# A change to a kernel

A Trainium2 kernel in raw Bass. Each change is traced through the code before it is run; then its result is given, and at the end why.

## The inputs

From the reference program:

~~~python
kernel_name = 'mk_gnn_preln_d4_gnn_r32_98f1df'
~~~

The reference program's inputs, by name, type and shape:

~~~text
x: float32 [50000, 64]
src: int32 [50000]
dst: int32 [50000]
edge_attr_64: float32 [50000, 64]
edge_weight: float32 [50000]
edge_weight1: float32 [50000, 1]
L0_gnn_W_f: float32 [192, 64]
L0_gnn_b_f: float32 [64]
L0_gnn_W_s: float32 [192, 64]
L0_gnn_b_s: float32 [64]
L1_gnn_W1: float32 [129, 64]
L1_gnn_b1: float32 [64]
L1_gnn_W2: float32 [64, 64]
L1_gnn_b2: float32 [64]
L2_gnn_W1l: float32 [64, 320]
L2_gnn_b1l: float32 [320]
L2_gnn_W1r: float32 [64, 320]
L2_gnn_b1r: float32 [320]
L2_gnn_att1: float32 [5, 64]
L2_gnn_bias1: float32 [64]
L2_gnn_W2l: float32 [64, 320]
L2_gnn_b2l: float32 [320]
L2_gnn_W2r: float32 [64, 320]
L2_gnn_b2r: float32 [320]
L2_gnn_att2: float32 [5, 64]
L2_gnn_bias2: float32 [64]
L2_gnn_Wfc: float32 [64, 64]
L2_gnn_bfc: float32 [64]
L3_gnn_W: float32 [64, 64]
L3_gnn_b: float32 [64]
L3_gnn_gamma: float32 [64]
L3_gnn_beta: float32 [64]
~~~

## The kernel

This version passes the check below. Parts that the changes do not touch are left out, as marked.

~~~python
from contextlib import ExitStack
import concourse.bass as bass
from concourse import mybir
F32 = mybir.dt.float32
BF16 = mybir.dt.bfloat16
I32 = mybir.dt.int32
ALU = mybir.AluOpType
ACT = mybir.ActivationFunctionType
AX = mybir.AxisListType
ds = bass.ds
P = 128
N = 50000
E = 50000
C = 64
# ... lines 15 to 19 left out
BLK = 4
PAIRS = TILES // (2 * BLK)
WIN = 2
NB = TILES // BLK
UN = 4
RINGS = 4
# ... lines 26 to 30 left out
GRP = 14
# ... lines 32 to 50 left out
class Phase(ExitStack):
    def __init__(self, nc):
        super().__init__()
        self.nc, self.sems = nc, []
    def sem(self, name):
        self.sems.append(self.nc.alloc_semaphore(name))
        return self.sems[-1]
# ... lines 58 to 62 left out
def wide(ap, axis, n):
    ap = ap.unsqueeze(axis)
    shape = list(ap.shape)
    shape[axis] = n
    return ap.broadcast_to(shape)
# ... lines 68 to 72 left out
def need(eng, sem, count):
    if not (isinstance(count, int) and count <= 0):
        eng.wait_ge(sem, count)
class Chain:
    def __init__(self, eng, sem):
        self.eng, self.sem, self.n = eng, sem, 0
    def __call__(self, ins):
        self.n += 1
        ins.then_inc(self.sem, 1)
        self.eng.wait_ge(self.sem, self.n)
def build(nc, io, out):
    top = ExitStack()
    with top:
        def sb(name, shape, dt=F32, ctx=top):
            return ctx.enter_context(nc.sbuf_tensor(name, shape, dt))
# ... lines 88 to 104 left out
        rel = sb("rel", [P, TILES])
# ... lines 106 to 115 left out
        ident = sb("ident", [P, P])
        iota_n = sb("iota_n", [P, WIN * P])
        iota_b = sb("iota_b", [P, TILES])
        iota_p = sb("iota_p", [P, WIN])
        ones = sb("ones", [P, P])
        eps = sb("eps", [P, 1])
# ... lines 122 to 129 stand in the diff
        w1b = sb("w1b", [P, P])
        b1b = sb("b1b", [P, C])
        wl = [sb(f"wl{g}", [P, HC]) for g in range(2)]
# ... lines 133 to 139 left out
        bfc = sb("bfc", [P, C])
# ... lines 141 to 166 left out
def setup(nc, io, S):
    acc, acc3, ident, ones, iota_n, iota_b = (S[k] for k in ("acc", "acc3", "ident", "ones", "iota_n", "iota_b"))
    dstf, rel, src_i, dst_i, gate = (S[k] for k in ("dstf", "rel", "src_i", "dst_i", "gate"))
    lo_i, extra_i, extra_n, extra_lo, eps, dst_d = (S[k] for k in ("lo_i", "extra_i", "extra_n", "extra_lo", "eps", "dst_d"))
    first_i, ahead, far_i = (S[k] for k in ("first_i", "ahead", "far_i"))
    with Phase(nc) as ctx:
        def sb(name, shape, dt=F32):
            return ctx.enter_context(nc.sbuf_tensor(name, shape, dt))
        def sem(name):
            return ctx.sem((name))
# ... lines 177 to 181 left out
        lo, hi, more, upto, base, wide_one, far_upto = (sb(n, [1, TILES]) for n in ("lo", "hi", "more", "upto", "base", "wide_one", "far_upto"))
# ... lines 183 to 186 left out
        step = sb("step", [P, EXTRA])
# ... lines 188 to 192 left out
        turned = [ctx.enter_context(nc.psum_tensor(f"turned{k}", [P, TILES], F32)) for k in range(3)]
# ... lines 194 to 211 left out
        b0, cut, whole = sb("b0", [3, 2 * C]), sb("cut", [3, 3, 2 * C]), sb("whole", [3, 2 * C])
        cut_b = sb("cut_b", [3, 2 * C], BF16)
# ... lines 214 to 234 left out
        for g in range(2):
# ... lines 236 to 247 left out
            for s, side in enumerate("lr"):
                bias = w[f"L2_gnn_b{n}{side}"]
# ... lines 250 to 254 left out
            att = w[f"L2_gnn_att{n}"]
# ... lines 256 to 282 left out
        with nc.Block() as block:
# ... lines 284 to 320 left out
            def _(pool):
# ... lines 322 to 330 left out
                nc.gpsimd.memset(ident[:, :], 0.0).then_inc(s_pool, 1)
# ... lines 332 to 335 left out
            def _(dve):
# ... lines 337 to 348 left out
                    chain(nc.vector.memset(S["wcat"][g][0:C, :, :], 0.0))
                chain(nc.vector.memset(S["w3"][:, :], 0.0))
                chain(nc.vector.memset(S["wfc"][:, :], 0.0))
# ... lines 352 to 357 stand in the diff
                                      rows_i[:, :].rearrange("t l c e -> t (l c e)")).then_inc(s_rows, 1)
                dve.wait_ge(s_turned, 1)
                chain(nc.vector.tensor_copy(src_i[:, :], turned[0][:, :]))
# ... lines 361 to 372 left out
                chain(nc.vector.tensor_tensor(wide_one[:, :], ends[:, :], clipped[0:1, :], ALU.subtract))
# ... lines 374 to 416 left out
                chain(nc.vector.tensor_scalar(step[:, :], step[:, :], 1.0, float(WIN), ALU.add, ALU.mult))
                chain(nc.vector.tensor_tensor(step[:, :], step[:, :], counted[:, 1, :], ALU.add))
                chain(nc.vector.tensor_copy(clipped[:, 0:1], lo_all[:, 0:1]))
                chain(nc.vector.tensor_scalar(step[:, :], step[:, :], clipped[:, 0:1], float(TILES - 1), ALU.add, ALU.min))
                chain(nc.vector.tensor_copy(extra_i[:, 1, :], step[0:1, :]))
                chain(nc.vector.tensor_scalar(extra_lo[:, :], step[:, :], float(P), None, ALU.mult))
                chain(nc.vector.scalar_tensor_tensor(out=rel[:, :], in0=lo_all[:, :], scalar=-float(P), in1=dstf[:, :],
                                                     op0=ALU.mult, op1=ALU.add))
                chain(nc.vector.tensor_tensor(ahead[:, :], dstf[:, :], turned[0][:, :], ALU.subtract))
                dve.sem_inc(s_rel, 1)
                dve.wait_ge(s_weights, 16 * len(weights))
                for i in range(3):
                    chain(nc.vector.tensor_copy(cut_b[:, :], b0[:, :]))
                    chain(nc.vector.tensor_copy(cut[:, i, :], cut_b[:, :]))
                    chain(nc.vector.tensor_tensor(b0[:, :], b0[:, :], cut[:, i, :], ALU.subtract))
                chain(nc.vector.tensor_scalar(whole[:, :], cut[:, 0, :], ident[0:3, 0:1], None, ALU.mult))
# ... lines 433 to 439 stand in the diff
                for g in range(2):
                    chain(nc.vector.tensor_reduce(bl_sum[g][:, :], bl_row[g][:, :].rearrange("p (h c) -> p c h", h=H), AX.X, ALU.add))
                    chain(nc.vector.scalar_tensor_tensor(out=S["gbias"][g][:, :], in0=bl_sum[g][:, :], scalar=1.0 / H, in1=S["gbias"][g][:, :],
                                                         op0=ALU.mult, op1=ALU.add))
                for g in range(2):
# ... lines 445 to 452 left out
                    for to, of in ((0, 0), (2, 8), (4, 2), (6, 4), (8, 6)):
                        chain(nc.vector.tensor_reduce(S["acat"][g][:, NQ, to:to + 2], heads[:, of:of + 2, :], AX.X, ALU.add))
# ... lines 455 to 461 left out
            def _(pe):
# ... lines 463 to 470 left out
                nc.tensor.matmul(ends[:, :], ident[:, P - 1:P], clipped[:, :], start=True, stop=True).then_inc(s_ends, 1)
# ... lines 472 to 488 left out
                for c in range(4):
                    tr = nc.tensor.transpose(rel_rows[:, c, :], ahead[:, c * CT:(c + 1) * CT], ident[:, :])
                tr.then_inc(s_ends, 1)
def node_pass(nc, S, layer):
    acc3, x_d, eps, deg_out = (S[k] for k in ("acc3", "x_d", "eps", "deg_out"))
    h_d = S["h_d"][0:TILES * P, :]
    G, DEEP = TILES // GRP, 4
    TWO = 2 if layer == 3 else DEEP
    SUMS_ON_ACT = layer in (1, 2)
    with Phase(nc) as ctx:
        def sem(name):
            return ctx.sem((f"{name}{layer}"))
        def sb(name, shape, deep=DEEP):
            return [ctx.enter_context(nc.sbuf_tensor(f"{name}{layer}_{k}", shape, F32)) for k in range(deep)]
        mean, var, rstd = sb("mean", [P, GRP]), sb("var", [P, GRP]), sb("rstd", [P, GRP])
        xc, sq, h = (sb(n, [P, GRP, C]) for n in ("xc", "sq", "h"))
        if layer == 3:
            xs, hd = sb("xs", [P, GRP, C], TWO), sb("hd", [P, GRP, C], TWO)
            dsc = ctx.enter_context(nc.sbuf_tensor(f"dsc{layer}", [P, TILES], F32))
        n_sum, n_mean, n_cent, n_sq, n_var, n_std, n_inv, n_h, n_add, n_dg, n_rec = (
# ... lines 509 to 519 left out
        with nc.Block() as block:
# ... lines 521 to 585 left out
            def _(act):
# ... lines 587 to 589 left out
                def square(g):
                    act.wait_ge(n_cent, g + 1)
                    need(act, n_var, g - DEEP + 1)
                    if SUMS_ON_ACT:
                        k = g % DEEP
                        need(act, n_std, g - DEEP + 1)
                        for b in range(GRP):
                            ins = nc.scalar.activation(sq[k][:, b, :], xc[k][:, b, :], ACT.Square, accum_out=var[k][:, b:b + 1])
                        ins.then_inc(n_var, 1)
                    else:
                        nc.scalar.activation(sq[g % DEEP][:, :, :], xc[g % DEEP][:, :, :], ACT.Square).then_inc(n_sq, 1)
                def root(g):
                    act.wait_ge(n_var, g + 1)
                    need(act, n_h, g - DEEP + 1)
                    nc.scalar.activation(rstd[g % DEEP][:, :], var[g % DEEP][:, :], ACT.Sqrt, bias=eps[:, 0:1], scale=1.0 / C).then_inc(n_std, 1)
                def by_degree(g):
# ... lines 606 to 609 left out
                    for b in range(GRP):
                        ins = nc.scalar.activation(hd[g % TWO][:, b, :], h[k][:, b, :], ACT.Copy, scale=dsc[:, g * GRP + b:g * GRP + b + 1])
                    ins.then_inc(n_dg, 1)
# ... lines 613 to 637 left out
def node_tables(nc, S):
    acc3, eps, ident, wab = (S[k] for k in ("acc3", "eps", "ident", "w1ab"))
    G, DEEP, TWO = TILES // GRP, 4, 2
    PARTS = ((0, 4), (4, 3))
    with Phase(nc) as ctx:
        name = "t1"
        def sem(n):
            return ctx.sem(f"{n}_{name}")
# ... lines 646 to 652 stand in the diff
        n_sum, n_mean, n_cent, n_sq, n_var, n_std, n_inv, n_h, n_turn, n_hT, n_prod, n_ab = (
            sem(n) for n in ("n_sum", "n_mean", "n_cent", "n_sq", "n_var", "n_std", "n_inv", "n_h", "n_turn", "n_hT", "n_prod", "n_ab"))
        n_out = [sem(f"n_out_{k}") for k in range(TWO)]
        rows = [S[t][0:TILES * P, :].rearrange("(g b p) c -> g p b c", p=P, b=GRP) for t in ("h_d", "g_d")]
        def bc(v):
            return wide(v[:, :], 2, C)
        def tiles(g):
            return slice(g * GRP, (g + 1) * GRP)
        with nc.Block() as block:
            @block.vector
            def _(dve):
                def add_up(g):
                    need(dve, n_cent, g - DEEP + 1)
                    nc.vector.tensor_reduce(mean[g % DEEP][:, :], acc3[:, tiles(g), :], AX.X, ALU.add).then_inc(n_sum, 1)
                def take_mean(g):
                    dve.wait_ge(n_sum, g + 1)
                    nc.vector.tensor_scalar(mean[g % DEEP][:, :], mean[g % DEEP][:, :], 1.0 / C, None, ALU.mult).then_inc(n_mean, 1)
# ... lines 670 to 676 stand in the diff
                    nc.vector.reciprocal(rstd[k][:, :], rstd[k][:, :]).then_inc(n_inv, 1)
                    need(dve, n_turn, 2 * (g - DEEP + 1))
                    dve.wait_ge(n_inv, g + 1)
                    nc.vector.scalar_tensor_tensor(out=h[k][:, :, :], in0=xc[k][:, :, :], scalar=0.0, in1=bc(rstd[k]),
# ... lines 681 to 691 left out
            def _(pool):
                for g in range(G):
                    pool.wait_ge(n_mean, g + 1)
                    need(pool, n_h, g - DEEP + 1)
                    nc.gpsimd.tensor_tensor(xc[g % DEEP][:, :, :], acc3[:, tiles(g), :], bc(mean[g % DEEP]), ALU.subtract).then_inc(n_cent, 1)
            @block.scalar
# ... lines 698 to 705 stand in the diff
                    nc.scalar.activation(rstd[g % DEEP][:, :], var[g % DEEP][:, :], ACT.Sqrt, bias=eps[:, 0:1], scale=1.0 / C).then_inc(n_std, 1)
                def take_turned(g):
# ... lines 708 to 728 left out
            def _(pe):
                def turn(g):
                    pe.wait_ge(n_h, g + 1)
                    for b, (first, count) in enumerate(PARTS):
                        need(pe, n_hT, 2 * (g - 1) + b + 1)
                        for j in range(count):
                            at = 2 * (first + j)
                            tr = nc.tensor.transpose(hTp[b][:, j * P:(j + 1) * P], h[g % DEEP][:, at:at + 2, :].rearrange("p t c -> p (t c)"), ident[:, :])
                        tr.then_inc(n_turn, 1)
# ... lines 738 to 746 left out
                for g in range(G + 1):
                    if g < G:
                        turn(g)
# ... lines 750 to 763 left out
        for u in range(lead, lead + unroll):
            body(i * unroll + u, u, i)
# ... lines 766 to 790 stand in the diff
            if t % 2:
                mm.then_inc(self.summed, 2)
    def windows(self, dve, n):
        return self.nc.values_load_multi_w_load_instructions(self.S["lo_i"][0:1, ds(n * BLK, BLK)], engines=(dve.engine,),
                                                             min_val=0, max_val=TILES - 1,
                                                             skip_runtime_bounds_check_because="setup clamps the node of an edge to N - 1 ahead of taking its tile")[1]
    def add(self, dve, n, los):
        for t in range(BLK):
            if t % 2 == 0:
                dve.wait_ge(self.summed, BLK * n + t + 2)
            need(dve, self.added, BLK * n + t)
            part = self.parts[t // 2]
            x = self.sums_to[:, ds(los[t], WIN), :]
            ins = self.nc.vector.tensor_tensor(x, x, part[:, t % 2, :, 0:x.shape[2]], ALU.add)
            if self.more is not None:
                y = self.more[:, ds(los[t], WIN), :]
                ins = self.nc.vector.tensor_tensor(y, y, part[:, t % 2, :, C:self.width], ALU.add)
            ins.then_inc(self.added, 1)
class NearRows:
    def __init__(self, nc, S, ctx, name, table, z, z_used):
        self.nc, self.S, self.z, self.z_used = nc, S, z, z_used
        self.table = table
        def sb(n, shape, count, dt=F32):
            return [ctx.enter_context(nc.sbuf_tensor(f"{n}_{name}_{k}", shape, dt)) for k in range(count)]
        self.near, self.relb, self.hotT = sb("near", [P, BLK, WIN, C], RINGS), sb("relb", [P, BLK * P], RINGS, BF16), sb("hotT", [P, WIN, BLK * P], 2)
        self.left, self.far = sb("left", [P, 1], RING, I32), sb("far", [P, 1], RING)
        self.rest = [self.hotT[0][:, 0, k * C:(k + 1) * C] for k in range(RING)]
        self.spare = sb("spare", [P, 1], RING)
        self.near_in = [ctx.sem(f"near_in_{name}_{k}") for k in range(RINGS)]
        self.relb_in = [ctx.sem(f"relb_in_{name}_{k}") for k in range(RINGS)]
        self.hotT_ready = ctx.sem(f"hotT_ready_{name}")
        self.left_ready, self.asked, self.rest_in, self.masked, self.rest_out = (
            [ctx.sem(f"{n}_{name}_{k}") for k in range(RING)] for n in ("left_ready", "asked", "rest_in", "masked", "rest_out"))
# ... lines 824 to 867 left out
    def gather(self, pool, gathered):
        for n in range(NB):
            if n >= RINGS:
                pool.wait_ge(self.z_used, n - RINGS + 1)
            for t in range(BLK):
                at = n * BLK + t
                self.nc.gpsimd.indirect_dma_start(
                    out=self.z[n % RINGS][:, t, SIDES[t % 2]], out_offset=None, in_=self.table[0:(TILES + 1) * P, :],
                    in_offset=bass.IndirectOffsetOnAxis(ap=self.S["src_i"][:, at:at + 1], axis=0)).then_inc(gathered[n % RINGS], 16)
    def load(self, sp, n, u):
# ... lines 878 to 883 left out
        for t in range(BLK):
            sp.dma_start(self.near[k][:, t, :, :], self.table[ds(first[t], WIN * P), :].rearrange("(p w) c -> p w c", w=WIN)).then_inc(self.near_in[k], 16)
# ... lines 886 to 889 left out
    def hot(self, dve, n, u, i):
        dve.wait_ge(self.relb_in[u % RINGS], 16 * (i + u // RINGS + 1))
        need(dve, self.z_used, n - 1)
# ... lines 893 to 908 stand in the diff
        mm.then_inc(self.z_used, 1)
class NearTerms:
    def __init__(self, nc, S, ctx, name, source, dest, z, z_used, width):
        self.nc, self.S, self.z, self.z_used = nc, S, z, z_used
        self.source, self.dest = source, dest
        def sb(n, shape, count, dt=F32):
            return [ctx.enter_context(nc.sbuf_tensor(f"{n}_{name}_{k}", shape, dt)) for k in range(count)]
        self.near, self.relb, self.hotT = sb("near", [P, BLK, WIN, width], RINGS), sb("relb", [P, BLK * P], RINGS, BF16), sb("hotT", [P, WIN, BLK * P], 2)
        self.from_i, self.to_i, self.far = sb("from_i", [P, 1], RING, I32), sb("to_i", [P, 1], RING, I32), sb("far", [P, 1], RING)
        flat = self.hotT[0][:, :, :].rearrange("p w e -> p (w e)")
        self.ours, self.theirs = ([flat[:, (2 * k + side) * width:(2 * k + side + 1) * width] for k in range(RING)] for side in range(2))
        self.spare = sb("spare", [P, 1], RING)
        self.row_of, self.joined_i = sb("row_of", [P, TILES + EXTRA], 1, I32)[0], sb("joined_i", [P, EXTRA], 1, I32)[0]
        self.near_in = [ctx.sem(f"near_in_{name}_{k}") for k in range(RINGS)]
        self.relb_in = [ctx.sem(f"relb_in_{name}_{k}") for k in range(RINGS)]
        self.hotT_ready, self.rows_ready, self.far_done = (ctx.sem(f"{n}_{name}") for n in ("hotT_ready", "rows_ready", "far_done"))
        self.left_ready, self.asked, self.far_in, self.joined, self.far_out = (
            [ctx.sem(f"{n}_{name}_{k}") for k in range(RING)] for n in ("left_ready", "asked", "far_in", "joined", "far_out"))
# ... lines 927 to 966 left out
    def store_far(self, sp):
        for k in range(RING):
            sp.sem_inc(self.far_out[k], 16)
        def body(i):
            for k in range(RING):
                sp.wait_ge(self.joined[k], i)
                sp.dma_start(self.source[ds(i * (RING * P) + (TILES + 1 - RING + k) * P, P), :], self.ours[k]).then_inc(self.far_out[k], 16)
# ... lines 974 to 977 left out
    def gather(self, pool, gathered):
        pool.wait_ge(self.far_done, 1)
        for n in range(NB):
            if n >= RINGS:
                pool.wait_ge(self.z_used, n - RINGS + 1)
            for t in range(BLK):
                at = n * BLK + t
                self.nc.gpsimd.indirect_dma_start(
                    out=self.z[n % RINGS][:, t, :], out_offset=None, in_=self.source[:, :],
                    in_offset=bass.IndirectOffsetOnAxis(ap=self.row_of[:, at:at + 1], axis=0)).then_inc(gathered[n % RINGS], 16)
    def load(self, sp, n, u):
# ... lines 989 to 994 left out
        for t in range(BLK):
            sp.dma_start(self.near[k][:, t, :, :], self.dest[ds(first[t], WIN * P), :].rearrange("(p w) c -> p w c", w=WIN)).then_inc(self.near_in[k], 16)
    def arrived(self, eng, u, i):
        eng.wait_ge(self.near_in[u % RINGS], 16 * BLK * (i + u // RINGS + 1))
    def hot(self, dve, n, u, i):
        dve.wait_ge(self.relb_in[u % RINGS], 16 * (i + u // RINGS + 1))
        need(dve, self.z_used, n - 1)
        for w in range(WIN):
            ins = self.nc.vector.tensor_scalar(self.hotT[u % 2][:, w, :], self.relb[u % RINGS][:, :], self.S["iota_p"][:, w:w + 1], None, ALU.is_equal)
        ins.then_inc(self.hotT_ready, 1)
def staggered(eng, lag, first, then, between=None):
# ... lines 1006 to 1013 left out
    if between is not None:
        between()
    for n in range(NB - lag, NB):
        then(n, n)
def gated_edges(nc, io, S):
    h_d, m_d, ident = S["h_d"], S["m_d"], S["ident"]
    m_rows = m_d.rearrange("(g b p) c -> g p b c", p=P, b=BLK)
    LAST_E = E - (NB - 1) * BLK * P
    with Phase(nc) as ctx:
        name = "e0"
        def sem(n):
            return ctx.sem(f"{n}_{name}")
        def ring(n, shape, count=RINGS):
            return [ctx.enter_context(nc.sbuf_tensor(f"{n}_{name}_{k}", shape, F32)) for k in range(count)]
        def ps(n, shape, count=2):
            return [ctx.enter_context(nc.psum_tensor(f"{n}_{name}_{k}", shape, F32)) for k in range(count)]
        z, att, m = ring("z", [P, BLK, 2 * C]), ring("att", [P, BLK, C]), ring("m", [P, BLK, MOVED])
# ... lines 1031 to 1037 stand in the diff
        f_step, s_step, sg_ready, soft_ready, s_blank = (sem(n) for n in ("f_step", "s_step", "sg_ready", "soft_ready", "s_blank"))
        def by_half(x):
            return x[:, :, :].rearrange("p (q h) c -> p h q c", h=2)
        near = NearRows(nc, S, ctx, name, h_d, z, z_used)
        with nc.Block() as block:
            @block.gpsimd
            def _(pool):
                near.fetch_rest(pool)
                near.gather(pool, gathered)
            @block.sync
            def _(sp):
                def load(n, u):
                    k = u % RINGS
                    near.load(sp, n, u)
                    need(sp, att_used, n - RINGS + 1)
                    sp.dma_start(att[k][:, :, :], io["edge_attr_64"][ds(n * BLK * P, BLK * P), :].rearrange("(b p) c -> p b c", p=P)).then_inc(att_in[k], 32)
                def load_last(n, u):
                    k, full, r0 = u % RINGS, LAST_E // P, n * BLK * P
                    near.load(sp, n, u)
                    sp.wait_ge(att_used, n - RINGS + 1)
                    sp.dma_start(att[k][:, 0:full, :], io["edge_attr_64"][r0:r0 + full * P, :].rearrange("(b p) c -> p b c", p=P)).then_inc(att_in[k], 16)
                    sp.dma_start(att[k][0:LAST_E - full * P, full, :], io["edge_attr_64"][r0 + full * P:E, :]).then_inc(att_in[k], 16)
# ... lines 1060 to 1078 left out
                    sp.wait_ge(m_out[k], 16 * len(range(k, NB, RINGS)))
            @block.tensor
            def _(pe):
# ... lines 1082 to 1093 stand in the diff
                    pe.wait_ge(aT_ready, n + 1)
                    need(pe, f_step, 2 * (n - 1))
                    need(pe, s_step, 2 * (n - 1))
                    need(pe, soft_ready, 2 * (n - 1))
                    for half in range(2):
                        nc.tensor.matmul(pre[k][:, half, 0:2, :].rearrange("p q c -> p (q c)"), S["ones3"][:, :], S["bias3"][:, :], start=True, stop=False,
# ... lines 1100 to 1120 left out
            def _(act):
                def copies(n, u):
# ... lines 1123 to 1125 left out
                    nc.scalar.copy(zT[k][:, :], zTp[:, :]).then_inc(zT_ready, 1)
                    act.wait_ge(att_used, n + 1)
                    nc.scalar.copy(aT[k][:, :], aTp[:, :]).then_inc(aT_ready, 1)
                def gates(n, u):
# ... lines 1130 to 1133 left out
                    nc.scalar.activation(by_half(ef[k]), pre[k][:, :, 0:2, 0:C], ACT.Exp, scale=-1.0).then_inc(f_step, 1)
                    act.wait_ge(s_step, 2 * n + 1)
                    nc.scalar.activation(ab[k][:, :, :], ab[k][:, :, :], ACT.Exp, scale=-1.0).then_inc(s_step, 1)
                    act.wait_ge(f_step, 2 * n + 1)
                    nc.scalar.activation(ef[k][:, :, :], ef[k][:, :, :], ACT.Ln, bias=1.0).then_inc(f_step, 1)
                    act.wait_ge(s_step, 2 * n + 2)
                    nc.scalar.activation(ln[k][:, :, :], ab[k][:, :, :], ACT.Ln, bias=1.0).then_inc(sg_ready, 1)
                    act.wait_ge(f_step, 2 * n + 2)
                    for t in range(BLK):
                        nc.scalar.activation(sg[k][:, t, :], ef[k][:, t, :], ACT.Exp, scale=-1.0,
                                             bias=S["gate"][:, ds(n * BLK + t, 1)]).then_inc(sg_ready, 1)
# ... lines 1145 to 1154 left out
            def _(dve):
# ... lines 1156 to 1172 left out
                def body(n, u, i):
                    near.hot(dve, n, u, i)
                    if has(n, 4):
                        sums.add(dve, n - 4, sums.windows(dve, n - 4))
# ... lines 1177 to 1184 stand in the diff
                message(NB - 1, 1)
                finish_message(NB - 1, NB - 1, (NB - 1) // RINGS)
                for n in range(NB - 2, NB):
                    sums.add(dve, n, sums.windows(dve, n))
def plain_edges(nc, io, S):
    h_d, m_d, ident = S["h_d"], S["m_d"], S["ident"]
    m_rows = m_d.rearrange("(g b p) c -> g p b c", p=P, b=BLK)
    LAST_E = E - (NB - 1) * BLK * P
    WIDTH = C + 1
    with Phase(nc) as ctx:
        name = "e1"
        def sem(n):
            return ctx.sem(f"{n}_{name}")
        def ring(n, shape, count=RINGS, dt=F32):
            return [ctx.enter_context(nc.sbuf_tensor(f"{n}_{name}_{k}", shape, dt)) for k in range(count)]
        def one(n, shape, dt=F32):
            return ring(n, shape, 1, dt)[0]
        def ps(n, shape, count=2):
            return [ctx.enter_context(nc.psum_tensor(f"{n}_{name}_{k}", shape, F32)) for k in range(count)]
# ... lines 1204 to 1206 left out
        sums = NodeSums(nc, S, ctx, name, WIDTH, S["deg_in"])
# ... lines 1208 to 1212 left out
        gathered, aux_in, m_out = ([sem(f"{n}_{k}_") for k in range(RINGS)] for n in ("gathered", "aux_in", "m_out"))
# ... lines 1214 to 1216 left out
        near = NearTerms(nc, S, ctx, name, h_d, S["g_d"], z, z_used, C)
        with nc.Block() as block:
# ... lines 1219 to 1256 left out
            def _(pe):
                def turn(n, u, i):
                    k, up = u % RINGS, uTp[u % 2]
                    need(pe, uT_ready, n - 1)
                    pe.wait_ge(gathered[k], 16 * BLK * (i + u // RINGS + 1))
                    for q in range(2):
                        nc.tensor.matmul(up[:, q * P:(q + 1) * P], z[k][:, 2 * q:2 * q + 2, :].rearrange("p t c -> p (t c)"), ident[:, :], start=(q == 0),
                                         stop=False, is_transpose=True, skip_group_check=True)
                    pe.wait_ge(aux_in[k], 32 * (i + u // RINGS + 1))
                    nc.tensor.matmul(up[:, 0:2 * P], S["w1t"][:, :], aux[k][:, :, :].rearrange("h r e -> h (r e)"), start=False, stop=False, skip_group_check=True)
                    near.arrived(pe, u, i)
                    pe.wait_ge(near.hotT_ready, n + 1)
                    for q in range(2):
                        for w in range(WIN):
                            for t in (2 * q, 2 * q + 1):
                                mm = nc.tensor.matmul(up[SIDES[t % 2], q * P:(q + 1) * P], near.near[k][:, t, w, :],
                                                      near.hotT[u % 2][:, w, t * P:(t + 1) * P], start=False, stop=(w == WIN - 1), skip_group_check=True)
                    mm.then_inc(z_used, 1)
# ... lines 1275 to 1317 left out
            def _(dve):
# ... lines 1319 to 1335 left out
                nc.vector.tensor_copy(iota_lo[:, :], S["iota_n"][:, 0:P]).then_inc(s_pre, 1)
# ... lines 1337 to 1339 left out
                def digits(n, u):
                    need(dve, counted, n - 1)
                    for t in range(BLK):
                        at = ds(n * BLK + t, 1)
                        nc.vector.tensor_scalar(hot_lo[u % 2][:, t, :], iota_lo[:, :], lof[:, at], None, ALU.is_equal)
                        ins = nc.vector.tensor_scalar(hot_hi[u % 2][:, t, :], iota_hi[:, :], hif[:, at], None, ALU.is_equal)
# ... lines 1346 to 1366 left out
def copied_edges(nc, S):
    m_rows = S["m_d"].rearrange("(g b p) c -> g p b c", p=P, b=BLK)
    with Phase(nc) as ctx:
        name = "e3"
        z = [ctx.enter_context(nc.sbuf_tensor(f"z_{name}_{k}", [P, BLK, MOVED], F32)) for k in range(RINGS)]
        sums = NodeSums(nc, S, ctx, name, C)
        gathered, stored = ([ctx.sem(f"{n}_{name}_{k}") for k in range(RINGS)] for n in ("gathered", "stored"))
# ... lines 1374 to 1419 left out
    more = S["deg_in"] if which == 1 else None
    width = {0: C, 1: C + 1, 2: C + H, 3: C + H, 4: C}[which]
# ... lines 1422 to 1427 left out
        m_in, at_ready, hot_ready, summed, added = (
            [ctx.sem(f"{n}_{name}_{k}") for k in range(RING)] for n in ("m_in", "at_ready", "hot_ready", "summed", "added"))
# ... lines 1430 to 1471 left out
                        nc.vector.tensor_scalar(hot[k][:, :], S["iota_n"][:, :], at[k][:, 0:1], None, ALU.is_equal).then_inc(hot_ready[k], 1)
# ... lines 1473 to 1485 left out
    def __init__(self, nc, ctx, acc, g):
        R, W = SP_ROWS, SCAN_W
        self.nc = nc
        views = [acc[0:R, k * W:(k + 1) * W] for k in range(13)]
        self.lg, self.ls, self.prev, self.nxt, self.fwd, self.bwd, self.pen_f, self.pen_b, self.mx, self.own, self.tot, self.pf, self.pb = views
        self.s_dst, self.s_mask, self.s_masked, self.s_early = (
            ctx.sem(f"{n}_s{g}") for n in ("s_dst", "s_mask", "s_masked", "s_early"))
# ... lines 1493 to 1523 left out
    ident, wcat, bcat, acat, lin_b = (S["ident"], *(S[n][g] for n in ("wcat", "bcat", "acat", "lin_b")))
# ... lines 1525 to 1529 left out
        def sb(n, shape, count=2):
            return [ctx.enter_context(nc.sbuf_tensor(f"{n}_{name}_{k}", shape, F32)) for k in range(count)]
        z, zT, logit = sb("z", [P, BLK, P], RINGS), sb("zT", [P, BLK * P]), sb("logit", [P, BLK * P])
        leak = sb("leak", [P, NQ, BLK * P])
        zTp = [ctx.enter_context(nc.psum_tensor(f"zTp_{name}_{k}", [P, BLK * P], F32)) for k in range(2)]
        tp = [ctx.enter_context(nc.psum_tensor(f"tp_{name}_{q}", [P, BLK * P], F32)) for q in range(NQ)]
        alp = ctx.enter_context(nc.psum_tensor(f"alp_{name}", [P, BLK * P], F32))
        gathered, hs_out, al_out = sems("gathered", RINGS), sems("hs_out"), sems("al_out")
        z_used, zT_ready, t_ready, leak_ready, alp_ready, logit_ready = (
            ctx.sem(f"{n}_{name}") for n in ("z_used", "zT_ready", "t_ready", "leak_ready", "alp_ready", "logit_ready"))
        near = NearRows(nc, S, ctx, name, table, z, z_used)
# ... lines 1541 to 1590 left out
                def turn(n, u, i):
                    need(pe, zT_ready, n - 1)
                    near.turn(pe, n, u, i, zTp[u % 2], gathered)
# ... lines 1594 to 1679 left out
def softmax_stats(nc, S, g):
    al, als, ident, ones, al_d, scans = (S[k] for k in ("al", "als", "ident", "ones", "al_d", "scan"))
# ... lines 1682 to 1684 left out
    with Phase(nc) as ctx:
        name = f"s{g}"
        def sb(n, shape):
            return ctx.enter_context(nc.sbuf_tensor(f"{n}_{name}", shape, F32))
# ... lines 1689 to 1700 left out
        with nc.Block() as block:
# ... lines 1702 to 1750 left out
            def _(dve):
# ... lines 1752 to 1799 left out
                for q in range(4):
                    dve.wait_ge(s_t, q + 1)
                    for r in range(4):
                        to, turn = turned(al, q, r)
                        cp = nc.vector.tensor_copy(to, turn)
                    cp.then_inc(s_c, 1)
def attention_messages(nc, S, g):
# ... lines 1807 to 1818 left out
    with Phase(nc) as ctx:
        name = f"m{g}"
        def sem(n):
            return ctx.sem(f"{n}_{name}")
# ... lines 1823 to 1827 left out
        sums = NodeSums(nc, S, ctx, name, C + H)
        hs_in, m_out = ([sem(f"{n}_{k}_") for k in range(RINGS)] for n in ("hs_in", "m_out"))
        xl_ready, weighted, step, als_in, m_ready, s_clear = (
# ... lines 1831 to 1921 left out
def attention_nodes(nc, S, g):
    UN, RINGS, LEAD = 8, 8, 10
    acc3, acc_h, deg_in, ident = S["acc3"], S["acc_h"], S["deg_in"], S["ident"]
# ... lines 1925 to 1929 left out
    with Phase(nc) as ctx:
# ... lines 1931 to 1933 left out
        def sem(n):
            return ctx.sem(f"{n}_{name}")
        def sb(n, shape, count=2):
            return [ctx.enter_context(nc.sbuf_tensor(f"{n}_{name}_{k}", shape, F32)) for k in range(count)]
# ... lines 1938 to 1943 left out
        fcp = ctx.enter_context(nc.psum_tensor(f"fcp_{name}", [P, BLK, C], F32))
# ... lines 1945 to 1954 left out
        with nc.Block() as block:
# ... lines 1956 to 1976 left out
            def _(pe):
                def turn(n, u, i):
                    pe.wait_ge(hn_in[u % RINGS], 16 * (i + u // RINGS + 1))
                    need(pe, hT_ready, n)
                    if g == 1:
                        need(pe, gT_ready, n - 3)
                    for q in range(2):
                        tr = nc.tensor.transpose(hTp[:, q * P:(q + 1) * P], hn[u % RINGS][:, 2 * q:2 * q + 2, :].rearrange("p t c -> p (t c)"), ident[:, :])
                    tr.then_inc(hTp_ready, 1)
# ... lines 1986 to 1993 left out
                def turn_back(n, k):
                    pe.wait_ge(total_ready, n + 1)
                    need(pe, gT_ready, n)
                    for q in range(2):
                        tr = nc.tensor.transpose(gTp[:, q * P:(q + 1) * P], total[k][:, 2 * q:2 * q + 2, :].rearrange("p t c -> p (t c)"), ident[:, :])
                    tr.then_inc(gTp_ready, 1)
# ... lines 2000 to 2006 stand in the diff
                                              start=False, stop=True, skip_group_check=True)
                    mm.then_inc(fcp_ready, 1)
                def body(n, u, i):
                    turn(n, u, i)
                    if g == 1 and has(n, 3):
                        turn_back(n - 3, (u + 1) % 2)
                    if has(n, 1):
                        project(n - 1, u + 1)
                    if g == 1 and has(n, 3):
# ... lines 2016 to 2026 left out
            def _(act):
# ... lines 2028 to 2033 left out
                def finish_g(n, u, r):
                    act.wait_ge(total_ready, n + 1)
                    need(act, g_out[u % RINGS], 16 * r)
                    nc.scalar.activation(gout[u % RINGS][:, :, :], total[u % 2][:, :, :], ACT.Relu).then_inc(g_ready, 1)
                def take_g(n, k):
                    act.wait_ge(gTp_ready, n + 1)
                    need(act, fcp_ready, n - 1)
                    nc.scalar.activation(gT[k][:, :], gTp[:, :], ACT.Relu, bias=S["gcol"][:, 0:1]).then_inc(gT_ready, 1)
# ... lines 2042 to 2103 left out
def finish(nc, S, out):
    acc, acc3, deg_in, ident, x_d = S["acc"], S["acc3"], S["deg_in"], S["ident"], S["x_d"]
    wide3, bn = S["w3"], S["bn"]
    NB, W = PAIRS, 2 * BLK * C
# ... lines 2108 to 2111 left out
    with Phase(nc) as ctx:
# ... lines 2113 to 2115 left out
        def sem(n):
            return ctx.sem((f"{n}_{name}"))
        def sb(n, shape, count=2):
            return [ctx.enter_context(nc.sbuf_tensor(f"{n}_{name}_{k}", shape, F32)) for k in range(count)]
# ... lines 2120 to 2122 left out
        sums, squares = one("sums", [P, NB]), one("squares", [P, NB])
        col = one("col", [P, 8])
        total, mean, neg_mean, std, scale, shift, neg_scale, neg_shift = (col[:, i:i + 1] for i in range(8))
        fs, aT = sb("fs", [P, BLK, 2, C]), sb("aT", [P, W])
        y = sb("y", [P, W])
        sq, e, neg = y, aT, [f[:, :, :, :].rearrange("p t h c -> p (t h c)") for f in fs]
        xin, o = sb("xin", [P, 2 * XG, BLK * C], XS), sb("o", [P, 2, BLK, C], OR)
        aTp = [ctx.enter_context(nc.psum_tensor(f"aTp_{name}_{k}", [P, W], F32)) for k in range(2)]
# ... lines 2131 to 2134 left out
        scaled, turned, aT_ready, hp_ready, h_done, s_sq = (
# ... lines 2136 to 2303 left out
~~~

## The check

Each version is built for the chip and then run in the instruction-level simulator with its race detector on. The run must end, and the outputs must be finite and agree with the reference within bounds. A version can fail by a data race, a semaphore race, a deadlock, NaN or inf, wrong values, a read of memory that it has not written, or a refusal by the build. The simulator fills memory that was never written with NaN and refuses most reads of bytes that still belong to an earlier tile.

## Change 1, to the kernel above

~~~diff
--- before.py
+++ after.py
@@ -122,8 +122,9 @@
         w0 = sb("w0", [P, 2 * C])
         w0s = sb("w0s", [P, 2 * C])
         w0a = sb("w0a", [P, 2 * C])
-        bias3 = sb("bias3", [3, BLK * C], BF16)
-        ones3 = sb("ones3", [3, P], BF16)
+        bias3 = sb("bias3", [P, BLK * C], BF16)
+        bfc3 = sb("bfc3", [P, BLK * C], BF16)
+        ones3 = sb("ones3", [P, P], BF16)
         w1ab = sb("w1ab", [P, 2 * C])
         w1t = sb("w1t", [2, P])
         b1 = sb("b1", [P, 1])
@@ -352,6 +353,8 @@
                 chain(nc.vector.memset(S["w1b"][:, :], 0.0))
                 chain(nc.vector.memset(S["w1t"][:, :], 0.0))
                 chain(nc.vector.memset(S["ones3"][:, :], 1.0))
+                chain(nc.vector.memset(S["bias3"][:, :], 0.0))
+                chain(nc.vector.memset(S["bfc3"][:, :], 0.0))
                 nc.vector.memset(ones[:, :], 1.0).then_inc(s_blank, 1)
                 dve.wait_ge(s_loaded, 15 * 16)
                 nc.vector.tensor_copy(rows_f[:, 0:2].rearrange("t l c e -> t (l c e)"),
@@ -433,7 +436,16 @@
                 for i in range(1, 3):
                     chain(nc.vector.scalar_tensor_tensor(out=whole[:, :], in0=cut[:, i, :], scalar=ident[0:3, i:i + 1], in1=whole[:, :],
                                                          op0=ALU.mult, op1=ALU.add))
-                chain(nc.vector.tensor_copy(S["bias3"][:, :].rearrange("p (q c) -> p q c", q=2), wide(whole[:, :], 1, 2)))
+                chain(nc.vector.tensor_copy(S["bias3"][0:3, :].rearrange("p (q c) -> p q c", q=2), wide(whole[:, :], 1, 2)))
+                for i in range(3):
+                    chain(nc.vector.tensor_copy(cut_b[:, 0:C], S["bfc"][0:3, :]))
+                    chain(nc.vector.tensor_copy(cut[:, i, 0:C], cut_b[:, 0:C]))
+                    chain(nc.vector.tensor_tensor(S["bfc"][0:3, :], S["bfc"][0:3, :], cut[:, i, 0:C], ALU.subtract))
+                chain(nc.vector.tensor_scalar(whole[:, 0:C], cut[:, 0, 0:C], ident[0:3, 0:1], None, ALU.mult))
+                for i in range(1, 3):
+                    chain(nc.vector.scalar_tensor_tensor(out=whole[:, 0:C], in0=cut[:, i, 0:C], scalar=ident[0:3, i:i + 1], in1=whole[:, 0:C],
+                                                         op0=ALU.mult, op1=ALU.add))
+                chain(nc.vector.tensor_copy(S["bfc3"][0:3, :].rearrange("p (q c) -> p q c", q=BLK), wide(whole[:, 0:C], 1, BLK)))
                 chain(nc.vector.tensor_reduce(bl_one[:, :], bl_col[:, :], AX.X, ALU.add))
                 chain(nc.vector.scalar_tensor_tensor(out=S["gcol"][:, :], in0=bl_one[:, :], scalar=1.0 / H, in1=S["gcol"][:, :],
                                                      op0=ALU.mult, op1=ALU.add))
@@ -646,7 +658,7 @@
         def sb(n, shape, deep=DEEP):
             return [ctx.enter_context(nc.sbuf_tensor(f"{n}_{name}_{k}", shape, F32)) for k in range(deep)]
         mean, var, rstd = sb("mean", [P, GRP]), sb("var", [P, GRP]), sb("rstd", [P, GRP])
-        xc, sq, h = (sb(n, [P, GRP, C]) for n in ("xc", "sq", "h"))
+        xc, sq, h = (sb(n, [P, GRP, C], deep) for n, deep in (("xc", DEEP), ("sq", DEEP - 1), ("h", DEEP)))
         hT, ab = sb("hT", [P, GRP // 2 * P], TWO), sb("ab", [P, GRP, 2, C], TWO)
         hTp = [ctx.enter_context(nc.psum_tensor(f"hTp_{name}_{b}", [P, 4 * P], F32)) for b in range(2)]
         abp = [ctx.enter_context(nc.psum_tensor(f"abp_{name}_{b}", [P, 2, 4, 2 * C], F32)) for b in range(2)]
@@ -670,7 +682,7 @@
                 def spread(g):
                     dve.wait_ge(n_sq, g + 1)
                     need(dve, n_std, g - DEEP + 1)
-                    nc.vector.tensor_reduce(var[g % DEEP][:, :], sq[g % DEEP][:, :, :], AX.X, ALU.add).then_inc(n_var, 1)
+                    nc.vector.tensor_reduce(var[g % DEEP][:, :], sq[g % (DEEP - 1)][:, :, :], AX.X, ALU.add).then_inc(n_var, 1)
                 def normalise(g):
                     k = g % DEEP
                     dve.wait_ge(n_std, g + 1)
@@ -698,8 +710,8 @@
             def _(act):
                 def square(g):
                     act.wait_ge(n_cent, g + 1)
-                    need(act, n_var, g - DEEP + 1)
-                    nc.scalar.activation(sq[g % DEEP][:, :, :], xc[g % DEEP][:, :, :], ACT.Square).then_inc(n_sq, 1)
+                    need(act, n_var, g - DEEP + 2)
+                    nc.scalar.activation(sq[g % (DEEP - 1)][:, :, :], xc[g % DEEP][:, :, :], ACT.Square).then_inc(n_sq, 1)
                 def root(g):
                     act.wait_ge(n_var, g + 1)
                     need(act, n_h, g - DEEP + 1)
@@ -766,25 +778,34 @@
 def has(n, least):
     return not (isinstance(n, int) and n < least)
 class NodeSums:
-    def __init__(self, nc, S, ctx, name, width, more=None):
-        self.nc, self.S, self.width, self.more = nc, S, width, more
+    def __init__(self, nc, S, ctx, name, width, more=None, on_act=BLK):
+        self.nc, self.S, self.width, self.more, self.on_act = nc, S, width, more, on_act
         self.sums_to = S["acc_h"] if width == C + H else S["acc3"]
         self.hots = [ctx.enter_context(nc.sbuf_tensor(f"hot_{name}_{k}", [P, BLK, WIN * P], F32)) for k in range(2)]
         self.parts = [ctx.enter_context(nc.psum_tensor(f"part_{name}_{k}", [P, 2, WIN, MOVED], F32)) for k in range(2)]
         self.apart, self.hot_ready, self.summed, self.added = (ctx.sem(f"{n}_{name}") for n in ("apart", "hot_ready", "summed", "added"))
+        self.matched = ctx.sem(f"matched_{name}") if on_act < BLK else None
     def hot(self, act, n, k):
         need(act, self.summed, BLK * (n - 1))
-        for t in range(BLK):
+        for t in range(self.on_act):
             ins = self.nc.scalar.activation(self.hots[k][:, t, :], self.S["iota_n"][:, :], ACT.Abs, scale=-1.0,
                                             bias=self.S["rel"][:, ds(n * BLK + t, 1)])
         ins.then_inc(self.apart, 1)
         act.wait_ge(self.apart, n + 1)
-        self.nc.scalar.activation(self.hots[k][:, :, :], self.hots[k][:, :, :], ACT.Relu, scale=-1.0, bias=1.0).then_inc(self.hot_ready, 1)
+        ours = self.hots[k][:, 0:self.on_act, :]
+        self.nc.scalar.activation(ours, ours, ACT.Relu, scale=-1.0, bias=1.0).then_inc(self.hot_ready, 1)
+    def match(self, dve, n, k):
+        need(dve, self.summed, BLK * (n - 1))
+        for t in range(self.on_act, BLK):
+            ins = self.nc.vector.tensor_scalar(self.hots[k][:, t, :], self.S["iota_n"][:, :], self.S["rel"][:, ds(n * BLK + t, 1)], None, ALU.is_equal)
+        ins.then_inc(self.matched, 1)
     def multiply(self, pe, n, k, m):
         need(pe, self.hot_ready, n + 1)
         for t in range(BLK):
             if t % 2 == 0:
                 need(pe, self.added, BLK * (n - 1) + t + 2)
+            if t == self.on_act:
+                need(pe, self.matched, n + 1)
             for w in range(WIN):
                 mm = self.nc.tensor.matmul(self.parts[t // 2][:, t % 2, w, :], self.hots[k][:, t, w * P:(w + 1) * P], m[:, t, :],
                                            start=True, stop=True)
@@ -893,16 +914,18 @@
         for w in range(WIN):
             ins = self.nc.vector.tensor_scalar(self.hotT[u % 2][:, w, :], self.relb[u % RINGS][:, :], self.S["iota_p"][:, w:w + 1], None, ALU.is_equal)
         ins.then_inc(self.hotT_ready, 1)
-    def turn(self, pe, n, u, i, zTp, gathered):
+    def turn(self, pe, n, u, i, zTp, gathered, step=2, between=None):
         k, ident = u % RINGS, self.S["ident"]
         pe.wait_ge(gathered[k], 16 * BLK * (i + u // RINGS + 1))
         self.arrived(pe, u, i)
         pe.wait_ge(self.hotT_ready, n + 1)
-        for r in range(0, BLK, 2):
-            for t in (r, r + 1):
+        for r in range(0, BLK, step):
+            for t in range(r, r + step):
                 self.nc.tensor.matmul(zTp[:, t * P:(t + 1) * P], self.z[k][:, t, :], ident[:, :], start=(t == 0), stop=False, is_transpose=True, skip_group_check=True)
+            if between is not None:
+                between()
             for w in range(WIN):
-                for t in (r, r + 1):
+                for t in range(r, r + step):
                     cols = slice(t * P, (t + 1) * P)
                     mm = self.nc.tensor.matmul(zTp[SIDES[1 - t % 2], cols], self.near[k][:, t, w, :], self.hotT[u % 2][:, w, cols], start=False,
                                                stop=(w == WIN - 1), skip_group_check=True)
@@ -1031,7 +1054,7 @@
         zT, aT = ring("zT", [P, BLK * P], 2), ring("aT", [P, 2 * P], 2)
         ef, sg, ab, ln = (ring(n, [P, BLK, C], 2) for n in ("ef", "sg", "ab", "ln"))
         zTp, aTp, pre = ps("zTp", [P, BLK * P], 1)[0], ps("aTp", [P, 2 * P], 1)[0], ps("pre", [P, 2, 4, 2 * C])
-        sums = NodeSums(nc, S, ctx, name, C)
+        sums = NodeSums(nc, S, ctx, name, C, on_act=2)
         gathered, att_in, m_out = ([sem(f"{n}_{k}_") for k in range(RINGS)] for n in ("gathered", "att_in", "m_out"))
         z_used, zT_ready, att_used, aT_ready, pre_ready, m_ready = (
             sem(n) for n in ("z_used", "zT_ready", "att_used", "aT_ready", "pre_ready", "m_ready"))
@@ -1082,12 +1105,13 @@
                 def turn(n, u, i):
                     k = u % RINGS
                     need(pe, zT_ready, n)
-                    near.turn(pe, n, u, i, zTp, gathered)
-                    pe.wait_ge(att_in[k], 32 * (i + u // RINGS + 1))
-                    need(pe, aT_ready, n)
-                    for q in range(2):
-                        tr = nc.tensor.transpose(aTp[:, q * P:(q + 1) * P], att[k][:, 2 * q:2 * q + 2, :].rearrange("p t c -> p (t c)"), ident[:, :])
-                    tr.then_inc(att_used, 1)
+                    def turn_att():
+                        pe.wait_ge(att_in[k], 32 * (i + u // RINGS + 1))
+                        need(pe, aT_ready, n)
+                        for q in range(2):
+                            tr = nc.tensor.transpose(aTp[:, q * P:(q + 1) * P], att[k][:, 2 * q:2 * q + 2, :].rearrange("p t c -> p (t c)"), ident[:, :])
+                        tr.then_inc(att_used, 1)
+                    near.turn(pe, n, u, i, zTp, gathered, BLK, turn_att)
                 def project(n, u):
                     k = u % 2
                     pe.wait_ge(zT_ready, n + 1)
@@ -1177,8 +1201,11 @@
                     if has(n, 2):
                         message(n - 2, u)
                         finish_message(n - 2, u + UN - 2, i + (u - 2) // RINGS)
+                    if has(n, 1):
+                        sums.match(dve, n - 1, (u + 1) % 2)
                 blocks(dve, body)
                 sums.add(dve, NB - 4, sums.windows(dve, NB - 4))
+                sums.match(dve, NB - 1, 1)
                 message(NB - 2, 0)
                 finish_message(NB - 2, NB - 2, (NB - 2) // RINGS)
                 sums.add(dve, NB - 3, sums.windows(dve, NB - 3))
@@ -2000,7 +2027,7 @@
                 def last_layer(n, k):
                     pe.wait_ge(gT_ready, n + 1)
                     need(pe, x_done, n)
-                    nc.tensor.matmul(fcp[:, :, :], S["ones"][0:1, 0:P], wide(S["bfc"][0:1, :], 1, BLK), start=True, stop=False,
+                    nc.tensor.matmul(fcp[:, :, :].rearrange("p t c -> p (t c)"), S["ones3"][:, :], S["bfc3"][:, :], start=True, stop=False,
                                      skip_group_check=True)
                     for q in range(2):
                         mm = nc.tensor.matmul(fcp[:, 2 * q:2 * q + 2, :].rearrange("p t c -> p (t c)"), gT[k][:, q * P:(q + 1) * P], wfc[:, :],
~~~

### Trace

1. Hunks in order.
 - Top: `bias3` and `ones3` become 128 partitions high, and `bfc3` `[P, 256]` BF16 is new.
 - Setup memsets: chained zeroing of `bias3` and `bfc3`.
 - Setup split: `bias3[0:3]` is written, then `S["bfc"][0:3]` is cut into three bf16 parts through `cut_b`, `cut`, `whole` into `bfc3[0:3]`.
 - `node_tables`: `sq` drops from 4 to 3 buffers; `spread` and `square` index modulo 3; the `n_var` wait is one higher.
 - `NodeSums`: `on_act`, a `matched` semaphore, a `match` on the vector engine, and a wait in `multiply`.
 - `NearRows.turn`: `step`, `between`.
 - `gated_edges`: `on_act=2`; attention transposes move between the z transposes and the near matmuls; `match` is called in the body at lag 1 and once in the tail.
 - `attention_nodes`: the bias matmul into `fcp` uses `ones3` and `bfc3`.

2. Space. `[3, 256]` BF16 already reserves 512 bytes on every partition, so the taller `bias3` and `ones3` cost nothing more. `bfc3` adds 512 bytes throughout. `node_tables` gives back 14 * 64 * 4 = 3584 bytes. No total can be formed for the other phases, and the growth is small.

3. Do the taller operands carry unwritten rows? `memset(S["ones3"][:, :], 1.0)` now covers 128 rows. `memset(S["bias3"][:, :], 0.0)` covers all rows before `bias3[0:3, :]` is filled. Rows 3 to 127 contribute 1 * 0 = 0. The edge matmul has K=128, M=128, N=256 and writes `pre[k][:, half, 0:2, :]`, 2 * 128 = 256 columns. Sound.

4. Is the `bfc` split right and ordered? Each instruction is in `chain`, which waits on its own increment, as a same-engine read after write requires. For i=0..2, `cut_b[:, 0:C]` rounds the remainder, `cut[:, i, 0:C]` widens it, and the subtraction leaves the next remainder. The scalar column `ident[0:3, i:i+1]` keeps part i on row i. The output views are `[3, 4, 64]` on both sides. `whole` has already been copied to `bias3` under a chained wait. Three bf16 parts hold about 24 bits, and ones times them sums in fp32, so the value survives.

5. Who writes `bfc` rows 1 and 2? The old read was only `S["bfc"][0:1, :]`; the tensor is `sb("bfc", [P, C])`. The loads sit in left-out lines, behind `dve.wait_ge(s_weights, 16 * len(weights))` or an earlier load wait. Row coverage cannot be read, and neither can any other reader of the now consumed rows 0 to 2. The 128-row declaration fits a broadcast load, and the one printed reader is replaced. This remains a risk, not a finding.

6. `fcp` matmul: the output `[P, 256]` fp32 is 1 KiB, inside one bank. `start=True` clears the bank's bits and writes all 256 columns, and the later `start=False` matmuls add. Per the Trainium skill's PSUM page, a matmul without the first flag accumulates where the bit is set, and the bias matmul set it for every column on all four quadrants. Stationary `ones3` and moving `bfc3` are both BF16 and start at partition 0. Closed.

7. Is `sq` modulo 3 safe? `square(3)` writes `sq[0]`, last read by `spread(0)`; it needs `n_var >= 3 - 4 + 2 = 1`, which is `spread(0)` complete. `square(27)` writes slot 0, last read by `spread(24)`, and needs 25. `square(2)` needs 0, skipped, slot fresh. Since `spread(g)` waited `n_sq >= g+1`, the write-after-write case is covered too. A cycle would need `spread(g-3)` held by `square(g)`. Its own waits are `n_sq >= g-2` and `n_std >= g-6`, both earlier groups. The loops giving queue order are left out.

8. `hots` sharing. ACT writes t=0,1 of `hots[k]`, and its Relu covers only `[:, 0:2, :]`. The vector engine writes t=2,3, which are disjoint bytes. Both `hot` and `match` wait `summed >= 4 * (n - 1)`. `multiply` increments `summed` by 2 at t=1 and t=3, so 4 per block, and the count means block n-2 is consumed. For n=2 it is 4, block 0; for n=97 it is 384, through block 95. The PE waits `hot_ready >= n+1` at the start and `matched >= n+1` at t=2. `match` increments once per block on its last instruction. In-order VectorE completion on a strict FIFO queue covers its t=2 write. Closed.

9. Values: the old pair gives relu(1 - |rel - iota|), which is 1 at equality and 0 otherwise for integers. `is_equal` gives the same. `rel` is integer arithmetic on node numbers and tile starts. The operands are fp32 in SBUF with a `[P, 1]` pointer scalar, all starting at partition 0, so there is no quadrant hazard.

10. Parity and coverage. N=50000 gives 391 tiles, a count that padding for pairs of 4 and groups of 14 takes to 392, so NB=98. In the body, `match(n-1, (u+1) % 2)` uses slot (u-1) mod 2; UN=4 keeps u and n in step. Bodies 1..97 match blocks 0..96, and the tail's `match(dve, NB - 1, 1)` does block 97, which is odd. Count 98, complete.

11. Does `match` in DVE body n deadlock? It waits for `summed >= 4(n-2)`, so `multiply(n-3)` must finish. That needs `added` up to 4(n-4)+4, supplied by `sums.add(n-4)` earlier in the same body. It also needs `matched >= n-2` (body n-2) and message n-3 (body n-1). For n=10: `multiply(7)` needs add(6), done in body 10 first; matched 8, set in body 8; message 7, from body 9. In the tail, `match(97)` needs `multiply(95)`, which needs add(94), printed one line above, and matched 96, from body 96. The data dependencies close.

12. PE queue order matters still. If the PE issued `multiply(n-3)` only after `turn(n+1)`, that turn would wait on `hotT_ready >= n+2` from DVE body n+1, behind `match(n-1)`, and a cycle would form. If it sits in PE body n or earlier, this cycle does not close. The PE body's lag is left out. DVE's message at n-2 and add at n-4 leave lag 3 as the middle slot for multiply, which fits, though it is not shown.

13. `turn` with step 4. `range(0, 4, 4)` gives r=0: transposes t=0..3, with only t=0 carrying `start`; then the attention transposes; then near matmuls with `start=False`. The four z transposes write disjoint 128-column ranges of one bank; t=0 clears its bits before the rest, and no later start in that bank wipes them. fp32 transposes set the bits per the Trainium skill, so the near matmuls add.

14. Attention transposes in the middle: `aTp` is another PSUM tensor, so its start cannot clear `zTp`. Its wait `need(pe, aT_ready, n)` asks for ACT `copies(n-1)`, which depends on `z_used` and `att_used` of n-1, both signalled in the previous turn. `att_in` comes from the sync loads, whose `att_used` wait is RINGS=4 blocks back. ACT still waits `att_used >= n+1` before reading `aTp`, and `z_used` is still attached to the last near matmul. No cycle, no early read.

15. Other `NodeSums` users default to `on_act=BLK`: t never equals 4, so `matched=None` is not touched. Other `near.turn` callers keep step 2 and no callback.

16. Weighing. No printed line yields a fault. The residual risks are a deadlock through the PE lag in step 12 and the unseen load of `bfc` rows 1 and 2. The riskiest new access is `match` overwriting `hots`, closed by `need(dve, self.summed, BLK * (n - 1))` with `if t == self.on_act` in `multiply`. The forecast is that the version passes.

Verdict before the run: it passes the check (chance of passing: 80 in 100).

### Result

The version passed the check. It also gave the right result on a Trainium2 chip.

## Why change 1 passed

A near version deadlocked:

~~~text
DeadlockException: Deadlock detected!
simulate(): machine quiescent with 23 timeline(s) still parked — deadlock:
  Core 0: DVE waits for PE, PE waits for DVE.
  The program has branches, so an instruction said to be still to come may never run.
  Core 0: DVE is stuck at I-5025 (TensorScalarPtr, kernel.py:800): summed_e0 (Sem102) is 380 and must be >= 384. PE I-3738 (Matmult, kernel.py:810) adds 2 on each pass of its loop, and PE is stuck in that loop at I-3919; 11 more instructions would add to it.
[cut]
~~~

From that version to this one:

~~~diff
--- before.py
+++ after.py
@@ -1205,6 +1205,6 @@
                         sums.match(dve, n - 1, (u + 1) % 2)
                 blocks(dve, body)
+                sums.add(dve, NB - 4, sums.windows(dve, NB - 4))
                 sums.match(dve, NB - 1, 1)
-                sums.add(dve, NB - 4, sums.windows(dve, NB - 4))
                 message(NB - 2, 0)
                 finish_message(NB - 2, NB - 2, (NB - 2) // RINGS)
~~~

The tail of the vector engine's program is where this could most easily have broken. `match` opens with `need(dve, self.summed, BLK * (n - 1))`, so `sums.match(dve, NB - 1, 1)` waits for `summed` 4 * 96 = 384, which is `multiply(95)` complete. `multiply(95)` itself waits with `need(pe, self.added, BLK * (n - 1) + t + 2)`, 378 at t=0 and 380 at t=2. `add(93)` leaves `added` at 376, so only `add(94)`, which is `NB - 4`, can supply both. The version issues `sums.add(dve, NB - 4, ...)` first, and the wait closes.

The near version swaps those two lines. Its message has the vector engine stuck at a TensorScalarPtr with `summed_e0` at 380, needing 384: blocks 0 to 94 are multiplied and block 95 is not. The add that would release it stands behind the blocked `match` on the same in-order queue. The message does not name the semaphore that the PE waits on at I-3919; likely it is `added`, below 378.

The deciding rule comes from the code: the match of block n needs the multiply of n-2, which needs the add of n-3, so that add must be issued before that match. The body keeps the same order, with `add(n - 4)` ahead of `match(n - 1)`.

The trace in hindsight. Step 11 decided it: "`match(97)` needs `multiply(95)`, which needs add(94), printed one line above". The near version's 380 against 384 confirms that chain. 

Steps 5, 7, 10 and 12 rested in part on left-out lines: the load of `bfc`, the queue order in `node_tables`, the definition of `TILES`, and the lag of `multiply` in the PE body, which step 12 placed at 3 by a guess. The pass settles that `bfc` rows 1 and 2 held usable values, and that the PE's order does not close a cycle; it does not show the lag itself. The near version's message speaks against 3: the PE is stuck inside its loop with block 95 not yet multiplied, and no body runs past block 97, so the lag is likely 2 at most. The chip run also gave the right result. Step 16 named the `hots` overwrite as riskiest, though the tail order in step 11 was the tighter place.

To carry over. When a software-pipelined kernel gains a stage on an engine that also frees buffers for its producer, trace the drained tail separately: with real block numbers, check that every release the new stage's wait depends on is issued earlier on that same queue.
